# DLRM tower kernel: deeper one-hot ring with an earlier build, and the Vector queue's residual-split and weight-split work moved within each step

A Trainium2 kernel in raw Bass, reviewed for correctness before it was run.

## The reference

~~~python
import numpy as np
import jax
import jax.numpy as jnp
def _softmax(x, axis=-1):
    return jax.nn.softmax(x, axis=axis)
def _gelu(x):
    return jax.nn.gelu(x, approximate=True)
def _silu(x):
    return jax.nn.silu(x)
def _sigmoid(x):
    return jax.nn.sigmoid(x)
def _layernorm(x, axis=-1, eps=1e-05):
    m = jnp.mean(x, axis=axis, keepdims=True)
    v = jnp.var(x, axis=axis, keepdims=True)
    return (x - m) / jnp.sqrt(v + eps)
def _scatter_add(tgt, idx, src, axis=0):
    return tgt.at[idx].add(src)
def _segment_sum(src, seg, n):
    return jax.ops.segment_sum(src, seg, n)
kernel_name = 'mk_dlrm_tower_d1_rec_r8_1a981c'
def setup_inputs(seed: int=0):
    np.random.seed(seed)
    _w = jnp.asarray
    def _rec_inputs():
        import jax
        import jax.numpy as jnp
        _tk = jax.random.key(seed)
        dense_ctx = jax.random.normal(jax.random.fold_in(_tk, 190), (2048, 16), jnp.float32)
        ids = jnp.stack([jax.random.randint(jax.random.fold_in(_tk, 200 + f), (2048,), 0, v, jnp.int32) for f, v in enumerate([125000, 1000, 12500, 12500, 1000, 12500, 12500, 12500, 1000, 1250, 12500, 1250, 1250, 12500, 1250, 125000, 125000, 1000, 1000, 1000, 12500, 1250, 125000, 12500, 1250, 125000, 125000, 1000, 12500, 1000, 1000, 1000, 1250, 1250, 1000, 1250, 1250, 12500, 1000, 1250])], axis=1)
        tbl_0 = 0.05 * jax.random.normal(jax.random.fold_in(_tk, 500 + 0), (125000, 32), jnp.float32)
        tbl_1 = 0.05 * jax.random.normal(jax.random.fold_in(_tk, 500 + 1), (1000, 32), jnp.float32)
        tbl_2 = 0.05 * jax.random.normal(jax.random.fold_in(_tk, 500 + 2), (12500, 32), jnp.float32)
        tbl_3 = 0.05 * jax.random.normal(jax.random.fold_in(_tk, 500 + 3), (12500, 32), jnp.float32)
        tbl_4 = 0.05 * jax.random.normal(jax.random.fold_in(_tk, 500 + 4), (1000, 32), jnp.float32)
        tbl_5 = 0.05 * jax.random.normal(jax.random.fold_in(_tk, 500 + 5), (12500, 32), jnp.float32)
        tbl_6 = 0.05 * jax.random.normal(jax.random.fold_in(_tk, 500 + 6), (12500, 32), jnp.float32)
        tbl_7 = 0.05 * jax.random.normal(jax.random.fold_in(_tk, 500 + 7), (12500, 32), jnp.float32)
        tbl_8 = 0.05 * jax.random.normal(jax.random.fold_in(_tk, 500 + 8), (1000, 32), jnp.float32)
        tbl_9 = 0.05 * jax.random.normal(jax.random.fold_in(_tk, 500 + 9), (1250, 32), jnp.float32)
        tbl_10 = 0.05 * jax.random.normal(jax.random.fold_in(_tk, 500 + 10), (12500, 32), jnp.float32)
        tbl_11 = 0.05 * jax.random.normal(jax.random.fold_in(_tk, 500 + 11), (1250, 32), jnp.float32)
        tbl_12 = 0.05 * jax.random.normal(jax.random.fold_in(_tk, 500 + 12), (1250, 32), jnp.float32)
        tbl_13 = 0.05 * jax.random.normal(jax.random.fold_in(_tk, 500 + 13), (12500, 32), jnp.float32)
        tbl_14 = 0.05 * jax.random.normal(jax.random.fold_in(_tk, 500 + 14), (1250, 32), jnp.float32)
        tbl_15 = 0.05 * jax.random.normal(jax.random.fold_in(_tk, 500 + 15), (125000, 32), jnp.float32)
        tbl_16 = 0.05 * jax.random.normal(jax.random.fold_in(_tk, 500 + 16), (125000, 32), jnp.float32)
        tbl_17 = 0.05 * jax.random.normal(jax.random.fold_in(_tk, 500 + 17), (1000, 32), jnp.float32)
        tbl_18 = 0.05 * jax.random.normal(jax.random.fold_in(_tk, 500 + 18), (1000, 32), jnp.float32)
        tbl_19 = 0.05 * jax.random.normal(jax.random.fold_in(_tk, 500 + 19), (1000, 32), jnp.float32)
        tbl_20 = 0.05 * jax.random.normal(jax.random.fold_in(_tk, 500 + 20), (12500, 32), jnp.float32)
        tbl_21 = 0.05 * jax.random.normal(jax.random.fold_in(_tk, 500 + 21), (1250, 32), jnp.float32)
        tbl_22 = 0.05 * jax.random.normal(jax.random.fold_in(_tk, 500 + 22), (125000, 32), jnp.float32)
        tbl_23 = 0.05 * jax.random.normal(jax.random.fold_in(_tk, 500 + 23), (12500, 32), jnp.float32)
        tbl_24 = 0.05 * jax.random.normal(jax.random.fold_in(_tk, 500 + 24), (1250, 32), jnp.float32)
        tbl_25 = 0.05 * jax.random.normal(jax.random.fold_in(_tk, 500 + 25), (125000, 32), jnp.float32)
        tbl_26 = 0.05 * jax.random.normal(jax.random.fold_in(_tk, 500 + 26), (125000, 32), jnp.float32)
        tbl_27 = 0.05 * jax.random.normal(jax.random.fold_in(_tk, 500 + 27), (1000, 32), jnp.float32)
        tbl_28 = 0.05 * jax.random.normal(jax.random.fold_in(_tk, 500 + 28), (12500, 32), jnp.float32)
        tbl_29 = 0.05 * jax.random.normal(jax.random.fold_in(_tk, 500 + 29), (1000, 32), jnp.float32)
        tbl_30 = 0.05 * jax.random.normal(jax.random.fold_in(_tk, 500 + 30), (1000, 32), jnp.float32)
        tbl_31 = 0.05 * jax.random.normal(jax.random.fold_in(_tk, 500 + 31), (1000, 32), jnp.float32)
        tbl_32 = 0.05 * jax.random.normal(jax.random.fold_in(_tk, 500 + 32), (1250, 32), jnp.float32)
        tbl_33 = 0.05 * jax.random.normal(jax.random.fold_in(_tk, 500 + 33), (1250, 32), jnp.float32)
        tbl_34 = 0.05 * jax.random.normal(jax.random.fold_in(_tk, 500 + 34), (1000, 32), jnp.float32)
        tbl_35 = 0.05 * jax.random.normal(jax.random.fold_in(_tk, 500 + 35), (1250, 32), jnp.float32)
        tbl_36 = 0.05 * jax.random.normal(jax.random.fold_in(_tk, 500 + 36), (1250, 32), jnp.float32)
        tbl_37 = 0.05 * jax.random.normal(jax.random.fold_in(_tk, 500 + 37), (12500, 32), jnp.float32)
        tbl_38 = 0.05 * jax.random.normal(jax.random.fold_in(_tk, 500 + 38), (1000, 32), jnp.float32)
        tbl_39 = 0.05 * jax.random.normal(jax.random.fold_in(_tk, 500 + 39), (1250, 32), jnp.float32)
        _rk = jax.random.fold_in(_tk, 7)
        W_top1 = 0.0354441 * jax.random.normal(jax.random.fold_in(_tk, 801), (796, 512), jnp.float32)
        W_top2 = 0.0441942 * jax.random.normal(jax.random.fold_in(_tk, 802), (512, 256), jnp.float32)
        W_top3 = 0.0625 * jax.random.normal(jax.random.fold_in(_tk, 803), (256, 1), jnp.float32)
        b_top1 = jnp.zeros((512,), jnp.float32)
        b_top2 = jnp.zeros((256,), jnp.float32)
        return (dense_ctx, ids, tbl_0, tbl_1, tbl_2, tbl_3, tbl_4, tbl_5, tbl_6, tbl_7, tbl_8, tbl_9, tbl_10, tbl_11, tbl_12, tbl_13, tbl_14, tbl_15, tbl_16, tbl_17, tbl_18, tbl_19, tbl_20, tbl_21, tbl_22, tbl_23, tbl_24, tbl_25, tbl_26, tbl_27, tbl_28, tbl_29, tbl_30, tbl_31, tbl_32, tbl_33, tbl_34, tbl_35, tbl_36, tbl_37, tbl_38, tbl_39, W_top1, b_top1, W_top2, b_top2, W_top3)
    dense_ctx, ids, tbl_0, tbl_1, tbl_2, tbl_3, tbl_4, tbl_5, tbl_6, tbl_7, tbl_8, tbl_9, tbl_10, tbl_11, tbl_12, tbl_13, tbl_14, tbl_15, tbl_16, tbl_17, tbl_18, tbl_19, tbl_20, tbl_21, tbl_22, tbl_23, tbl_24, tbl_25, tbl_26, tbl_27, tbl_28, tbl_29, tbl_30, tbl_31, tbl_32, tbl_33, tbl_34, tbl_35, tbl_36, tbl_37, tbl_38, tbl_39, W_top1, b_top1, W_top2, b_top2, W_top3 = _rec_inputs()
    def _L0_rec_setup():
        import jax, jax.numpy as jnp
        import numpy as np
        NUM_FIELDS = 40
        _I_IDX, _J_IDX = np.triu_indices(NUM_FIELDS, k=1)
        key = jax.random.key(seed)
        k1, k2 = jax.random.split(key)
        batch, num_fields, embed_dim = (1024, NUM_FIELDS, 32)
        num_interactions = num_fields * (num_fields - 1) // 2
        embeddings = jax.random.normal(k1, (batch, num_fields, embed_dim), dtype=jnp.float32)
        W = jax.random.normal(k2, (num_interactions, embed_dim, embed_dim), dtype=jnp.float32)
        return {'embeddings': embeddings, 'W': W}
    _L0_rec_all = _L0_rec_setup()
    _L0_rec_in = {k: v for k, v in _L0_rec_all.items() if k in ('W',)}
    del _L0_rec_all
    return {'dense_ctx': dense_ctx, 'ids': ids, 'tbl_0': tbl_0, 'tbl_1': tbl_1, 'tbl_2': tbl_2, 'tbl_3': tbl_3, 'tbl_4': tbl_4, 'tbl_5': tbl_5, 'tbl_6': tbl_6, 'tbl_7': tbl_7, 'tbl_8': tbl_8, 'tbl_9': tbl_9, 'tbl_10': tbl_10, 'tbl_11': tbl_11, 'tbl_12': tbl_12, 'tbl_13': tbl_13, 'tbl_14': tbl_14, 'tbl_15': tbl_15, 'tbl_16': tbl_16, 'tbl_17': tbl_17, 'tbl_18': tbl_18, 'tbl_19': tbl_19, 'tbl_20': tbl_20, 'tbl_21': tbl_21, 'tbl_22': tbl_22, 'tbl_23': tbl_23, 'tbl_24': tbl_24, 'tbl_25': tbl_25, 'tbl_26': tbl_26, 'tbl_27': tbl_27, 'tbl_28': tbl_28, 'tbl_29': tbl_29, 'tbl_30': tbl_30, 'tbl_31': tbl_31, 'tbl_32': tbl_32, 'tbl_33': tbl_33, 'tbl_34': tbl_34, 'tbl_35': tbl_35, 'tbl_36': tbl_36, 'tbl_37': tbl_37, 'tbl_38': tbl_38, 'tbl_39': tbl_39, 'W_top1': W_top1, 'b_top1': b_top1, 'W_top2': W_top2, 'b_top2': b_top2, 'W_top3': W_top3, 'L0_rec_W': _L0_rec_in['W']}
def reference(dense_ctx, ids, tbl_0, tbl_1, tbl_2, tbl_3, tbl_4, tbl_5, tbl_6, tbl_7, tbl_8, tbl_9, tbl_10, tbl_11, tbl_12, tbl_13, tbl_14, tbl_15, tbl_16, tbl_17, tbl_18, tbl_19, tbl_20, tbl_21, tbl_22, tbl_23, tbl_24, tbl_25, tbl_26, tbl_27, tbl_28, tbl_29, tbl_30, tbl_31, tbl_32, tbl_33, tbl_34, tbl_35, tbl_36, tbl_37, tbl_38, tbl_39, W_top1, b_top1, W_top2, b_top2, W_top3, L0_rec_W):
    import jax
    import jax.numpy as jnp
    def _L0_rec_ref(embeddings, W):
        import jax, jax.numpy as jnp
        import numpy as np
        NUM_FIELDS = 40
        _I_IDX, _J_IDX = np.triu_indices(NUM_FIELDS, k=1)
        vi = embeddings[:, _I_IDX, :]
        vj = embeddings[:, _J_IDX, :]
        return jnp.einsum('bke,kef,bkf->bk', vi, W, vj)
    e = jnp.stack([tbl_0[ids[:, 0]], tbl_1[ids[:, 1]], tbl_2[ids[:, 2]], tbl_3[ids[:, 3]], tbl_4[ids[:, 4]], tbl_5[ids[:, 5]], tbl_6[ids[:, 6]], tbl_7[ids[:, 7]], tbl_8[ids[:, 8]], tbl_9[ids[:, 9]], tbl_10[ids[:, 10]], tbl_11[ids[:, 11]], tbl_12[ids[:, 12]], tbl_13[ids[:, 13]], tbl_14[ids[:, 14]], tbl_15[ids[:, 15]], tbl_16[ids[:, 16]], tbl_17[ids[:, 17]], tbl_18[ids[:, 18]], tbl_19[ids[:, 19]], tbl_20[ids[:, 20]], tbl_21[ids[:, 21]], tbl_22[ids[:, 22]], tbl_23[ids[:, 23]], tbl_24[ids[:, 24]], tbl_25[ids[:, 25]], tbl_26[ids[:, 26]], tbl_27[ids[:, 27]], tbl_28[ids[:, 28]], tbl_29[ids[:, 29]], tbl_30[ids[:, 30]], tbl_31[ids[:, 31]], tbl_32[ids[:, 32]], tbl_33[ids[:, 33]], tbl_34[ids[:, 34]], tbl_35[ids[:, 35]], tbl_36[ids[:, 36]], tbl_37[ids[:, 37]], tbl_38[ids[:, 38]], tbl_39[ids[:, 39]]], axis=1)
    z = _L0_rec_ref(e, L0_rec_W)
    z = z.reshape(z.shape[0], -1)
    h = jnp.concatenate([z, dense_ctx], axis=1)
    h = jnp.maximum(h @ W_top1 + b_top1, 0.0)
    h = jnp.maximum(h @ W_top2 + b_top2, 0.0)
    y = h @ W_top3
    return y
_drawn_inputs = setup_inputs
def setup_inputs(seed=0):
    import zlib
    import numpy as np
    out = dict(_drawn_inputs(seed))
    spreads = {'b_top1': (0.0, 0.1), 'b_top2': (0.0, 0.1)}
    factors = {}
    for name, (base, spread) in spreads.items():
        noise = np.random.default_rng([zlib.crc32(name.encode()), seed]).standard_normal(out[name].shape)
        drawn = base * np.exp(spread * noise) if base else spread * noise
        out[name] = jnp.asarray(drawn.astype(out[name].dtype))
    for name, factor in factors.items():
        out[name] = (out[name] * factor).astype(out[name].dtype)
    return out
~~~

## The kernel before

This version passed the check below.

~~~python
from contextlib import ExitStack
import numpy as np
import concourse.bass as bass
from concourse import mybir
P = 128
B = 2048
F = 40
D = 32
NS = 4
N = B // NS
NT = N // P
GS = P // D
NG = F // GS
OHG = 2
GG = NG - OHG
PV = 125
SLOT = 4
SPT = D // SLOT
STEPS = [(gs, gd) for gs in range(NG) for gd in range(gs + 1)]
ROW = [g * (g + 1) // 2 for g in range(NG + 1)]
OWN = [(3, 0, 0), (0, 1, 0), (0, 2, 0), (2, 3, 0), (1, 2, 1), (1, 3, 1)]
NJ = len(STEPS)
KT = (NJ + SPT - 1) // SPT
UNITS = [2 if gs != gd else 1 for gs, gd in STEPS]
UOFF = [sum(UNITS[:j]) for j in range(NJ + 1)]
NU = UOFF[-1]
LAST = NJ - 1
H1, H2 = 512, 256
RING = 3
PR = 4
WR = 5
WC = 4
NWC = (NJ + WC - 1) // WC
STAGES = 3
SR = 4
ZC = 3
OR = 4
DENSE = 16
SELW = D + (SPT - 1) * SLOT
ALU = mybir.AluOpType
ACT = mybir.ActivationFunctionType
F32, F32R, BF16, F16, I32 = (mybir.dt.float32, mybir.dt.float32r, mybir.dt.bfloat16, mybir.dt.float16,
                             mybir.dt.int32)
EARLY = 3
EARLY_TURN_AT = {2: 53}
TAKE_AT = [46, 51]
def turn_at(s, j):
    table = FIRST_TURN_AT if is_first(s) else TURN_AT
    return next((g for g in table if table[g] == j), None)
def lookups_at(s, j, kts):
    spread = FIRST_LOOKUP_AT if is_first(s) else LOOKUP_AT
    return [(g, k) for g, (a, b) in enumerate(spread) for k in range(kts[g]) if a + k * (b - a) // kts[g] == j]
def is_first(s):
    return isinstance(s, int) and s == 0
FIRST_TURN_AT = {3: 0, 4: 6, 5: 13, 6: 18, 7: 25, 8: 32, 9: 39}
TURN_AT = {3: 0, 4: 2, 5: 8, 6: 14, 7: 20, 8: 27, 9: 36}
FIRST_LOOKUP_AT = [(40, 46), (47, 52)]
LOOKUP_AT = [(37, 46), (47, 52)]
SPLIT_AT = {c: 8 + 2 * (c - KT) for c in range(KT, NWC)}
MLP_AT = [(3, 8), (9, 14), (15, 20), (21, 27), (28, 31), (31, 34), (34, 36)]
MLP_K = [KT] * (H1 // P) + [H1 // P] * (H2 // P) + [H2 // P]
NM = len(MLP_K)
ZCOPY_AT = 28
def mlp_at(j):
    return [(t, k) for t, (a, b) in enumerate(MLP_AT) for k in range(MLP_K[t])
            if a + k * (b - a) // MLP_K[t] == j]
def ring_slot(u):
    return 1 if u == NU - 1 else u % RING
def unit_before(u):
    return next(v for v in range(u - 1, -NU, -1) if ring_slot(v % NU) == ring_slot(u))
def stack_slot(g):
    return (g - 1) % (SR - 1) if g else SR - 1
def row_before(g):
    return next((back, r) for back, rows in ((0, range(g - 1, -1, -1)), (1, range(NG - 1, -1, -1)))
                for r in rows if stack_slot(r) == stack_slot(g))
def z_tile_done(j):
    return j // SPT if j % SPT == SPT - 1 or j == NJ - 1 else None
def build(nc, vocab, ids_oh, ids_g, ctxT, w_pairs, w1, w2, vecs, consts, tables, scratch,
          w_parts, out):
    kts = [vocab[g * GS] // PV for g in range(OHG)]
    KTM = max(kts)
    OHSTEPS = sum(kts)
    assert all(v == kts[i // GS] * PV for i, v in enumerate(vocab[:OHG * GS]))
    with ExitStack() as ctx:
        def sb(name, shape, dt):
            return ctx.enter_context(nc.sbuf_tensor(name, shape, dt))
        def sem(name):
            return ctx.enter_context(nc.semaphore(name))
        ring = ctx.enter_context(nc.psum_tensor("ring", [P, RING, 2, N], F32))
        zbank = ctx.enter_context(nc.psum_tensor("zbank", [P, N], F32))
        misc = ctx.enter_context(nc.psum_tensor("misc", [P, N], F32))
        wst = sb("wst", [P, WR, GS, P], F32R)
        stack = sb("stack", [P, SR, GS, N], F32R)
        ehi = sb("ehi", [P, N], F32R)
        elo = sb("elo", [P, N], F32R)
        w1s = sb("w1s", [P, KT, H1], F32)
        w2s = sb("w2s", [P, H1 // P, H2], F32)
        vec = sb("vec", [P, 8], F32)
        con = sb("con", [P, consts.shape[1]], F32)
        enat = sb("enat", [P, GG, NT, P], F32)
        eT = sb("eT", [P, NG, N], F32)
        idx = sb("idx", [P, GG, NT, GS], I32)
        idraw = sb("idraw", [P, OHG * GS * B // P], I32)
        idhalf = sb("idhalf", [P, OHG * GS * B // P], F16)
        idb = sb("idb", [P, OHG, GS, N], F16)
        hot = sb("hot", [P, OR, GS, N], BF16)
        tsplit = [sb(f"tsplit{g}", [P, 3, GS, kts[g], D], BF16) for g in range(OHG)]
        prod = sb("prod", [P, PR, 2, N], F32)
        zcur = sb("zcur", [P, ZC, N], F32)
        zprev = sb("zprev", [P, KT, N], F32)
        h1 = sb("h1", [P, H1 // P, N], F32)
        h2 = sb("h2", [P, H2 // P, N], F32)
        yrow = sb("yrow", [1, N], F32)
        dense = sb("dense", [DENSE, N], F32)
        def stage(g):
            return h1[:].rearrange("p k n -> p (k n)")[0:PV, (g % 2) * GS * KTM * D:(g % 2 + 1) * GS * KTM * D]\
                .rearrange("p (f k d) -> p f k d", f=GS, d=D)
        def rest(g):
            return h2[:].rearrange("p k n -> p (k n)")[0:PV, 0:GS * KTM * D].rearrange("p (f k d) -> p f k d", f=GS, d=D)
        def w_raw(c):
            return w1s[0:w_rows(c), c % KT]
        def w_part(c, part):
            return prod[0:w_rows(c), c, part] if c < PR else zprev[0:w_rows(c), part * STAGES + (c - PR) % STAGES]
        def w_rows(c):
            return min(WC, NJ - c * WC) * D
        sel = con[:, 0:SELW]
        dsel = con[0:DENSE, SELW:SELW + GS * D]
        c0 = SELW + GS * D
        vcol = [con[:, c0 + g * KTM:c0 + (g + 1) * KTM] for g in range(OHG)]
        ident = con[:, c0 + OHG * KTM:c0 + OHG * KTM + P]
        b1c, b2c, w3c = vec[:, 0:4], vec[:, 4:6], vec[:, 6:8]
        idraw_in = sem("idraw_in")
        idhalf_ready = sem("idhalf_ready")
        idhalf_out = sem("idhalf_out")
        con_in = sem("con_in")
        vec_in = sem("vec_in")
        wraw_in = [sem(f"wraw_in{c}") for c in range(NWC)]
        w_hi = sem("w_hi")
        w_lo = sem("w_lo")
        w_out = [sem(f"w_out{c}") for c in range(NWC)]
        w_in = [sem(f"w_in{i}") for i in range(WR)]
        elo_ready = sem("elo_ready")
        elo_stacked = sem("elo_stacked")
        stack_in = [sem(f"stack_in{i}") for i in range(SR)]
        w1_in = sem("w1_in")
        w2_in = sem("w2_in")
        table_in = [sem(f"table_in{g}") for g in range(OHG)]
        part_hi = sem("part_hi")
        part_rest = sem("part_rest")
        part_mid = sem("part_mid")
        part_lo = sem("part_lo")
        idb_in = [sem(f"idb_in{g}") for g in range(OHG)]
        idx_in = [sem(f"idx_in{g}") for g in range(GG)]
        gathered = [sem(f"gathered{g}") for g in range(GG)]
        dense_in = sem("dense_in")
        hot_ready = sem("hot_ready")
        hot_used = sem("hot_used")
        turned = sem("turned")
        mlp_ready = sem("mlp_ready")
        et_ready = sem("et_ready")
        ehi_stacked = sem("ehi_stacked")
        mlp_ev = sem("mlp_ev")
        u_ready = sem("u_ready")
        multiplied = sem("multiplied")
        reduced = sem("reduced")
        z_ev = sem("z_ev")
        z_moved = sem("z_moved")
        y_stored = sem("y_stored")
        pool_passed = sem("pool_passed")
        pe_passed = sem("pe_passed")
        def last_dst(t):
            return ring[:, t % RING, 0] if t else misc[:]
        block = ctx.enter_context(nc.Block())
        def stacks(s, g):
            per_slice = sum(stack_slot(r) == stack_slot(g) for r in range(NG))
            return 32 * (s * per_slice + sum(stack_slot(r) == stack_slot(g) for r in range(g + 1)))
        def wait_apart(eng, s, value, passed):
            eng.wait_ge(s, value)
            eng.sem_inc(passed, 1)
        @block.sync
        def _(sp):
            def load_raw(c):
                sp.dma_start(w_raw(c), w_pairs[c * WC * D:c * WC * D + w_rows(c)]).then_inc(wraw_in[c], 16)
            def load_ids_broadcast(s):
                for g in range(OHG):
                    src = scratch.rearrange("(g f s n) -> s g f n", g=OHG, f=GS, s=NS)[s, g]
                    sp.dma_start(idb[:, g], src.partition_broadcast(P)).then_inc(idb_in[g], 16)
            def load_indices(s, g):
                sp.wait_ge(gathered[g - OHG], s * (16 * NT * GS))
                sp.dma_start(idx[:, g - OHG], ids_g[s, :, g - OHG]).then_inc(idx_in[g - OHG], 16)
            def build_stack(s, g):
                slot = stack_slot(g)
                sp.wait_ge(ehi_stacked, s * NG + g + 1)
                sp.dma_start(stack[D:2 * D, slot].bitcast(F32), stack[0:D, slot].bitcast(F32)).then_inc(stack_in[slot], 16)
                sp.wait_ge(elo_stacked, s * NG + g + 1)
                sp.dma_start(stack[3 * D:4 * D, slot].bitcast(F32), stack[2 * D:3 * D, slot].bitcast(F32)).then_inc(stack_in[slot], 16)
            def slice_loads(s, last=False):
                if not last:
                    sp.wait_ge(hot_ready, s * OHSTEPS + OHSTEPS)
                    load_ids_broadcast(s + 1)
                    load_indices(s + 1, OHG)
                if not is_first(s):
                    sp.wait_ge(reduced, s * NU)
                    sp.dma_start(dense[:], ctxT[s]).then_inc(dense_in, 16)
                for j in range(NJ):
                    if is_first(s):
                        for c in SPLIT_AT:
                            if SPLIT_AT[c] == j:
                                store_parts(c)
                    g = turn_at(s, j)
                    if g is not None:
                        build_stack(s, g)
                        if not last:
                            load_indices(s + 1, g)
                if is_first(s):
                    sp.wait_ge(w_lo, NWC)
                    sp.dma_start(w1s[:], w1).then_inc(w1_in, 16)
                    sp.dma_start(w2s[:], w2).then_inc(w2_in, 16)
                if not last:
                    for g in range(EARLY):
                        build_stack(s + 1, g)
            def store_parts(c):
                sp.wait_ge(w_lo, c + 1)
                for part in range(2):
                    n = w_rows(c) // D
                    sp.dma_start(w_parts[c * WC:c * WC + n, part], w_part(c, part)).then_inc(w_out[c], 16)
                if c + KT < NWC:
                    load_raw(c + KT)
            sp.dma_start(idraw[:], ids_oh).then_inc(idraw_in, 16)
            load_raw(0)
            load_raw(1)
            sp.wait_ge(idhalf_ready, 1)
            sp.dma_start(scratch.rearrange("(p n) -> p n", p=P), idhalf[:]).then_inc(idhalf_out, 16)
            sp.dma_start(idx[:, 0], ids_g[0, :, 0]).then_inc(idx_in[0], 16)
            sp.dma_start(con[:], consts).then_inc(con_in, 16)
            load_raw(2)
            load_raw(3)
            sp.wait_ge(idhalf_out, 16)
            load_ids_broadcast(0)
            for c in range(4, KT):
                load_raw(c)
            for c in range(KT):
                store_parts(c)
            sp.dma_start(dense[:], ctxT[0]).then_inc(dense_in, 16)
            for g in range(EARLY):
                build_stack(0, g)
            sp.dma_start(vec[:], vecs).then_inc(vec_in, 16)
            slice_loads(0)
            with sp.Fori(1, NS - 1) as s:
                slice_loads(s)
            slice_loads(NS - 1, last=True)
        @block.gpsimd
        def _(pool):
            def gather_slice(s):
                for g in range(GG):
                    pool.wait_ge(idx_in[g], s * 16 + 16)
                    if not is_first(s):
                        wait_apart(pool, turned, (s - 1) * GG + g + 1, pool_passed)
                    for f in range(GS):
                        for t in range(NT):
                            pool.indirect_dma_start(
                                out=enat[:, g, t, f * D:(f + 1) * D], out_offset=None,
                                in_=tables[(OHG + g) * GS + f],
                                in_offset=bass.IndirectOffsetOnAxis(ap=idx[:, g, t, f:f + 1], axis=0),
                            ).then_inc(gathered[g], 16)
            gather_slice(0)
            with pool.Fori(1, NS) as s:
                gather_slice(s)
        @block.vector
        def _(dve):
            def split_tables(g):
                dve.wait_ge(part_hi, g + 1)
                if g:
                    dve.wait_ge(part_lo, g)
                nc.vector.tensor_tensor(rest(g), stage(g), tsplit[g][0:PV, 0], ALU.subtract).then_inc(part_rest, 1)
                dve.wait_ge(part_mid, g + 1)
                nc.vector.tensor_tensor(tsplit[g][0:PV, 2], rest(g), tsplit[g][0:PV, 1],
                                        ALU.subtract).then_inc(part_lo, 1)
            def build_hot(s, g, k):
                n = sum(kts[:g]) + k
                if k == 0:
                    dve.wait_ge(idb_in[g], s * 16 + 16)
                if n >= OR:
                    dve.wait_ge(hot_used, s * OHSTEPS + (n - OR + 1))
                elif n == 0 and not is_first(s):
                    dve.wait_ge(hot_used, s * OHSTEPS)
                nc.vector.tensor_scalar(hot[0:PV, n % OR], idb[0:PV, g], vcol[g][0:PV, k:k + 1],
                                        None, ALU.is_equal).then_inc(hot_ready, 1)
            def split_w(c):
                dve.wait_ge(w_hi, c + 1)
                if c >= PR + STAGES:
                    dve.wait_ge(w_out[c - STAGES], 16 * 2)
                nc.vector.tensor_tensor(w_part(c, 1).bitcast(F32R), w_raw(c), w_part(c, 0),
                                        ALU.subtract).then_inc(w_lo, 1)
            def low_parts(s, g):
                dve.wait_ge(et_ready, s * NG + g + 1)
                if g or not is_first(s):
                    dve.wait_ge(elo_stacked, s * NG + g)
                nc.vector.tensor_tensor(elo[:], eT[:, g], ehi[:].bitcast(F32),
                                        ALU.subtract).then_inc(elo_ready, 1)
            def multiply(s, last=False):
                for j, (gs, gd) in enumerate(STEPS):
                    if is_first(s):
                        for c in SPLIT_AT:
                            if SPLIT_AT[c] == j:
                                split_w(c)
                    if not last:
                        for g, k in lookups_at(s, j + 1, kts):
                            build_hot(s + 1, g, k)
                    for u in range(UOFF[j], UOFF[j + 1]):
                        dve.wait_ge(u_ready, s * NU + u + 1)
                        if u >= PR or not is_first(s):
                            dve.wait_ge(reduced, s * NU + (u - PR + 1))
                        elif u < PR:
                            dve.wait_ge(w_out[u], 16 * 2)
                        e_d = eT[:, gd:gd + 1, :].to_broadcast([P, 2, N])
                        nc.vector.tensor_tensor(prod[:, u % PR], ring[:, ring_slot(u)], e_d,
                                                ALU.mult).then_inc(multiplied, 1)
                    g = turn_at(s, j)
                    if g is not None:
                        low_parts(s, g)
                    if not last:
                        for g in EARLY_TURN_AT:
                            if EARLY_TURN_AT[g] == j:
                                low_parts(s + 1, g)
                        if j in TAKE_AT:
                            low_parts(s + 1, TAKE_AT.index(j))
            dve.wait_ge(idraw_in, 16)
            nc.vector.tensor_copy(idhalf[:], idraw[:]).then_inc(idhalf_ready, 1)
            for c in range(PR):
                split_w(c)
            for g in range(OHG):
                split_tables(g)
            dve.wait_ge(con_in, 16)
            for g in range(OHG):
                for k in range(kts[g]):
                    build_hot(0, g, k)
                if g == 0:
                    for c in range(PR, KT):
                        split_w(c)
            for g in range(EARLY):
                low_parts(0, g)
            multiply(0)
            with dve.Fori(1, NS - 1) as s:
                multiply(s)
            multiply(NS - 1, last=True)
        @block.scalar
        def _(act):
            def take_group(s, g):
                if not is_first(s):
                    act.wait_ge(multiplied, (s - 1) * NU + UOFF[ROW[NG - 1] + g + 1])
                nc.scalar.activation(ehi[:], misc[:], ACT.Copy)
                nc.scalar.activation(eT[:, g], misc[:], ACT.Copy).then_inc(et_ready, 1)
                back, row = row_before(g)
                if not (back and is_first(s)):
                    act.wait_ge(u_ready, (s - back) * NU + UOFF[ROW[row + 1]])
                act.wait_ge(et_ready, s * NG + g + 1)
                for f in range(GS):
                    cp = nc.scalar.activation(stack[0:D, stack_slot(g), f], eT[f * D:(f + 1) * D, g], ACT.Copy)
                cp.then_inc(ehi_stacked, 1)
                act.wait_ge(elo_ready, s * NG + g + 1)
                for f in range(GS):
                    cp = nc.scalar.activation(stack[2 * D:3 * D, stack_slot(g), f], elo[f * D:(f + 1) * D].bitcast(F32), ACT.Copy)
                cp.then_inc(elo_stacked, 1)
            def load_w(s, j):
                if is_first(s):
                    act.wait_ge(w_out[j // WC], 16 * 2)
                act.dma_start(wst[:, j % WR].bitcast(F32), w_parts[j].partition_broadcast(2)).then_inc(w_in[j % WR], 16)
            def split_w(c):
                act.wait_ge(wraw_in[c], 16)
                if c >= PR + STAGES:
                    act.wait_ge(w_out[c - STAGES], 16 * 2)
                nc.scalar.activation(w_part(c, 0).bitcast(F32R), w_raw(c), ACT.Copy).then_inc(w_hi, 1)
            def take_z(s, k):
                dst = zcur[:, k] if k < ZC else zprev[:, k]
                nc.scalar.activation(dst, zbank[:], ACT.Copy).then_inc(z_ev, 1)
            def take_mlp(t, done, src):
                act.wait_ge(mlp_ready, done + t + 1)
                if t < H1 // P:
                    nc.scalar.activation(h1[:, t], src, ACT.Relu, bias=b1c[:, t:t + 1]).then_inc(mlp_ev, 1)
                elif t < NM - 1:
                    m = t - H1 // P
                    nc.scalar.activation(h2[:, m], src, ACT.Relu, bias=b2c[:, m:m + 1]).then_inc(mlp_ev, 1)
                else:
                    nc.scalar.activation(yrow[:], src[0:1], ACT.Copy).then_inc(mlp_ev, 1)
            def store_y(s):
                act.wait_ge(mlp_ev, s * NM + NM)
                act.dma_start(out[s], yrow[:]).then_inc(y_stored, 16)
            def slice_copies(s, last=False):
                if not is_first(s):
                    act.wait_ge(reduced, s * NU)
                    take_z(s - 1, KT - 1)
                for j in range(NJ):
                    if is_first(s):
                        for c in SPLIT_AT:
                            if SPLIT_AT[c] == j:
                                split_w(c)
                    if j + WR < NJ or not last:
                        act.wait_ge(u_ready, s * NU + UOFF[j + 1])
                        load_w(s + (j + WR) // NJ, (j + WR) % NJ)
                    k = z_tile_done(j - 1) if j else None
                    if k is not None:
                        act.wait_ge(reduced, s * NU + UOFF[j])
                        take_z(s, k)
                    g = turn_at(s, j)
                    if g is not None:
                        act.wait_ge(turned, s * GG + (g - OHG + 1))
                        take_group(s, g)
                    for g in EARLY_TURN_AT:
                        if EARLY_TURN_AT[g] == j and not last:
                            act.wait_ge(turned, (s + 1) * GG + (g - OHG + 1))
                            take_group(s + 1, g)
                    if not is_first(s):
                        for t, k in mlp_at(j):
                            if k == MLP_K[t] - 1:
                                take_mlp(t, (s - 1) * NM, misc[:])
                                if t == NM - 1:
                                    store_y(s - 1)
                    if j == ZCOPY_AT:
                        if is_first(s):
                            for c in range(NWC - STAGES, NWC):
                                act.wait_ge(w_out[c], 16 * 2)
                        act.wait_ge(z_ev, s * KT + ZC)
                        nc.scalar.activation(zprev[:, 0:ZC], zcur[:], ACT.Copy).then_inc(z_moved, 1)
                    if j in TAKE_AT and not last:
                        g = TAKE_AT.index(j)
                        act.wait_ge(hot_used, (s + 1) * OHSTEPS + sum(kts[:g + 1]))
                        take_group(s + 1, g)
            for g in range(OHG):
                for f in range(GS):
                    act.dma_start(stage(g)[:, f], tables[g * GS + f].rearrange("(p k) d -> p k d", k=kts[g]))\
                       .then_inc(table_in[g], 16)
            for c in range(PR):
                split_w(c)
            for g in range(OHG):
                act.wait_ge(table_in[g], 16 * GS)
                nc.scalar.activation(tsplit[g][0:PV, 0], stage(g), ACT.Copy).then_inc(part_hi, 1)
                act.wait_ge(part_rest, g + 1)
                nc.scalar.activation(tsplit[g][0:PV, 1], rest(g), ACT.Copy).then_inc(part_mid, 1)
            for g in range(1, GG):
                act.dma_start(idx[:, g], ids_g[0, :, g]).then_inc(idx_in[g], 16)
            for c in range(PR, KT):
                split_w(c)
            for g in range(EARLY):
                if g < OHG:
                    act.wait_ge(hot_used, sum(kts[:g + 1]))
                else:
                    act.wait_ge(turned, g - OHG + 1)
                take_group(0, g)
                if g == 0:
                    for j in range(WR):
                        load_w(0, j)
            slice_copies(0)
            act.wait_ge(vec_in, 16)
            with act.Fori(1, NS - 1) as s:
                slice_copies(s)
            slice_copies(NS - 1, last=True)
            act.wait_ge(reduced, NS * NU)
            take_z(NS - 1, KT - 1)
            for t in range(NM):
                take_mlp(t, (NS - 1) * NM, last_dst(t))
            store_y(NS - 1)
            act.wait_ge(y_stored, NS * 16)
        @block.tensor
        def _(pe):
            def look_up(s, g, k):
                n = sum(kts[:g]) + k
                if k == 0 and is_first(s):
                    pe.wait_ge(part_lo, g + 1)
                pe.wait_ge(hot_ready, s * OHSTEPS + n + 1)
                for part in range(3):
                    for f in range(GS):
                        mm = nc.tensor.matmul(misc[f * D:(f + 1) * D], tsplit[g][0:PV, part, f, k],
                                              hot[0:PV, n % OR, f], start=(k == 0 and part == 0),
                                              stop=(k == kts[g] - 1 and part == 2))
                mm.then_inc(hot_used, 1)
            def turn(s, g):
                pe.wait_ge(gathered[g - OHG], s * (16 * NT * GS) + 16 * NT * GS)
                for t in range(NT):
                    mm = nc.tensor.transpose(misc[:, t * P:(t + 1) * P], enat[:, g - OHG, t], ident)
                mm.then_inc(turned, 1)
            def make_unit(s, u):
                j = next(i for i in range(NJ) if UOFF[i + 1] > u)
                gs, gd = STEPS[j]
                h = u - UOFF[j]
                if h == 0:
                    if gd == 0:
                        pe.wait_ge(stack_in[stack_slot(gs)], stacks(s, gs))
                    pe.wait_ge(w_in[j % WR], (s * (NJ // WR) + j // WR + 1) * 16)
                v = unit_before(u)
                if v >= 0 or not is_first(s):
                    pe.wait_ge(multiplied, s * NU + v + 1)
                if gs != gd:
                    parts = [(2 * h + i, i) for i in range(2)]
                else:
                    parts = [(a, i) for i in range(2) for a in sorted({a for a, d, half in OWN if half == i})]
                for n, (a, i) in enumerate(parts):
                    mm = nc.tensor.matmul(ring[:, ring_slot(u), i], wst[:, j % WR, a], stack[:, stack_slot(gs), a],
                                          start=(n == 0 or parts[n - 1][1] != i),
                                          stop=(n == len(parts) - 1 or parts[n + 1][1] != i))
                mm.then_inc(u_ready, 1)
            def reduce(s, j):
                gs, gd = STEPS[j]
                k, m = j // SPT, j % SPT
                pick = sel[:, SELW - D - m * SLOT:SELW - m * SLOT]
                if m == 0 and (k or not is_first(s)):
                    pe.wait_ge(z_ev, s * KT + k)
                in_tile = range(k * SPT, j)
                last = z_tile_done(j) is not None
                if last and k == KT - 1:
                    if is_first(s):
                        pe.wait_ge(dense_in, 16)
                    else:
                        wait_apart(pe, dense_in, s * 16 + 16, pe_passed)
                    for a in range(GS):
                        nc.tensor.matmul(zbank[a * D:(a + 1) * D], dsel[:, a * D:(a + 1) * D], dense[:],
                                         start=False, stop=(gs == gd and a >= 2), skip_group_check=True)
                u = UOFF[j]
                if gs != gd:
                    for h in range(2):
                        pe.wait_ge(multiplied, s * NU + u + h + 1)
                        for i in range(2):
                            a = 2 * h + i
                            fresh = m == 0 or (a >= 2 and all(STEPS[q][0] == STEPS[q][1] for q in in_tile))
                            mm = nc.tensor.matmul(zbank[a * D:(a + 1) * D], pick, prod[:, (u + h) % PR, i],
                                                  start=fresh, stop=last, skip_group_check=True)
                        mm.then_inc(reduced, 1)
                else:
                    pe.wait_ge(multiplied, s * NU + u + 1)
                    for i in range(2):
                        mm = nc.tensor.matmul(zbank[i * D:(i + 1) * D], pick, prod[:, u % PR, i],
                                              start=(m == 0), stop=last, skip_group_check=True)
                    mm.then_inc(reduced, 1)
            def mlp(s, t, k, dst):
                if t < H1 // P:
                    if t == 0 and k == 0:
                        pe.wait_ge(z_moved, s + 1)
                    if t == 0 and k >= ZC:
                        pe.wait_ge(z_ev, s * KT + k + 1)
                    w, x = w1s[:, k, t * P:(t + 1) * P], zprev[:, k]
                elif t < NM - 1:
                    if k == 0:
                        pe.wait_ge(mlp_ev, s * NM + H1 // P)
                    m = t - H1 // P
                    w, x = w2s[:, k, m * P:(m + 1) * P], h1[:, k]
                else:
                    if k == 0:
                        pe.wait_ge(mlp_ev, s * NM + NM - 1)
                    w, x, dst = w3c[:, k:k + 1], h2[:, k], dst[0:1]
                mm = nc.tensor.matmul(dst, w, x, start=(k == 0), stop=(k == MLP_K[t] - 1))
                if k == MLP_K[t] - 1:
                    mm.then_inc(mlp_ready, 1)
            def slice_steps(s, last=False):
                misc_free = (et_ready, s * NG + EARLY)
                for j in range(NJ):
                    if j < LAST:
                        make_unit(s, UOFF[j + 1])
                    elif not last:
                        make_unit(s + 1, 0)
                    if j:
                        reduce(s, j - 1)
                    elif not is_first(s):
                        reduce(s - 1, LAST)
                    if j < LAST and UNITS[j + 1] == 2:
                        make_unit(s, UOFF[j + 1] + 1)
                    g = turn_at(s, j)
                    if g is not None:
                        pe.wait_ge(*misc_free)
                        turn(s, g)
                        misc_free = (et_ready, s * NG + g + 1)
                    for g in EARLY_TURN_AT:
                        if EARLY_TURN_AT[g] == j and not last:
                            pe.wait_ge(*misc_free)
                            turn(s + 1, g)
                            misc_free = (et_ready, (s + 1) * NG + g + 1)
                    if not is_first(s):
                        for t, k in mlp_at(j):
                            if k == 0:
                                pe.wait_ge(*misc_free)
                                misc_free = (mlp_ev, (s - 1) * NM + t + 1)
                            mlp(s - 1, t, k, misc[:])
                    if not last:
                        for g, k in lookups_at(s, j, kts):
                            if k == 0:
                                pe.wait_ge(*misc_free)
                                misc_free = (et_ready, (s + 1) * NG + g + 1)
                            look_up(s + 1, g, k)
                    elif LAST - KT < j < LAST:
                        if j == LAST - KT + 1:
                            pe.wait_ge(*misc_free)
                        mlp(s, 0, j - (LAST - KT + 1), last_dst(0))
            pe.wait_ge(con_in, 16)
            for g in range(EARLY):
                if g:
                    pe.wait_ge(et_ready, g)
                if g < OHG:
                    for k in range(kts[g]):
                        look_up(0, g, k)
                else:
                    make_unit(0, 0)
                    turn(0, g)
            slice_steps(0)
            pe.wait_ge(w1_in, 16)
            pe.wait_ge(w2_in, 16)
            pe.wait_ge(vec_in, 16)
            with pe.Fori(1, NS - 1) as s:
                slice_steps(s)
            slice_steps(NS - 1, last=True)
            reduce(NS - 1, LAST)
            for t in range(NM):
                if t == 1:
                    pe.wait_ge(multiplied, NS * NU)
                if t > RING:
                    pe.wait_ge(mlp_ev, (NS - 1) * NM + t - RING + 1)
                for k in range(0 if t else KT - 1, MLP_K[t]):
                    mlp(NS - 1, t, k, last_dst(t))
def field_order(vocab):
    small = sorted((f for f in range(F) if vocab[f] % PV == 0), key=lambda f: (vocab[f], f))[:OHG * GS]
    return small + [f for f in range(F) if f not in small]
def pair_index(i, j):
    return i * (2 * F - i - 1) // 2 + (j - i - 1)
def lay_out_pairs(W, order):
    def mat(src, dst):
        return W[pair_index(src, dst)] if src < dst else W[pair_index(dst, src)].T
    pairs = np.zeros((NJ, D, GS, GS, D), W.dtype)
    for j, (gs, gd) in enumerate(STEPS):
        for a in range(GS):
            for b in range(GS):
                if gs != gd or any((a, b) == own[:2] for own in OWN):
                    pairs[j, :, a, b] = mat(order[gs * GS + a], order[gd * GS + b])
    return pairs.reshape(NJ * D, GS * P)
def top_rows(order):
    rows = np.zeros((P, KT), np.int64)
    for j, (gs, gd) in enumerate(STEPS):
        k, m = j // SPT, j % SPT
        for a in range(GS):
            for q in range(GS):
                if gs != gd:
                    pair = (order[gs * GS + a], order[gd * GS + q])
                elif any((q, a) == own[1:] for own in OWN):
                    source = next(own[0] for own in OWN if (q, a) == own[1:])
                    pair = (order[gs * GS + source], order[gs * GS + q])
                else:
                    continue
                rows[a * D + m * SLOT + q, k] = pair_index(min(pair), max(pair))
    for a in range(GS):
        for r in range(SLOT):
            rows[a * D + (SPT - 1) * SLOT + r, KT - 1] = F * (F - 1) // 2 + a * SLOT + r
    return rows
def constants(kts):
    KTM = max(kts)
    sel = np.zeros((P, SELW), np.float32)
    sel[np.arange(P), SELW - D + np.arange(P) // D] = 1
    dsel = np.zeros((P, GS * D), np.float32)
    for r in range(DENSE):
        dsel[r, (r // SLOT) * D + (SPT - 1) * SLOT + r % SLOT] = 1
    vcol = np.zeros((P, len(kts), KTM), np.float32)
    for g, k in enumerate(kts):
        vcol[:, g, :k] = np.arange(P)[:, None] * k + np.arange(k)
    return np.concatenate([sel, dsel, vcol.reshape(P, -1), np.eye(P, dtype=np.float32)], axis=1)
def kernel(dense_ctx, ids, W_top1, b_top1, W_top2, b_top2, W_top3, L0_rec_W, **tables):
    import numpy as _np
    import concourse.bacc as _bacc
    from concourse import mybir as _mybir
    from concourse.bass_utils import run_bass_kernel_spmd as _run
    tabs = [_np.asarray(tables[f"tbl_{f}"]) for f in range(F)]
    order = field_order([t.shape[0] for t in tabs])
    vocab = [tabs[f].shape[0] for f in order]
    kts = [vocab[g * GS] // PV for g in range(OHG)]
    idT = _np.asarray(ids).T[order]
    noh = OHG * GS
    w_pairs = lay_out_pairs(_np.asarray(L0_rec_W), order)
    arrays = {
        "ids_oh": idT[:noh].reshape(P, -1),
        "ids_g": idT[noh:].reshape(GG, GS, NS, NT, P).transpose(2, 4, 0, 3, 1),
        "ctxT": _np.asarray(dense_ctx).reshape(NS, N, DENSE).transpose(0, 2, 1),
        "w_pairs": w_pairs,
        "w1": _np.asarray(W_top1)[top_rows(order)],
        "w2": _np.asarray(W_top2).reshape(H1 // P, P, H2).transpose(1, 0, 2),
        "vecs": _np.concatenate([_np.asarray(x).reshape(-1, P).T for x in (b_top1, b_top2, W_top3)], axis=1),
        "consts": constants(kts),
    }
    for i, f in enumerate(order):
        arrays[f"table{i}"] = tabs[f]
    arrays = {k: _np.ascontiguousarray(v) for k, v in arrays.items()}
    nc = _bacc.Bacc("TRN2", target_bir_lowering=False, num_devices=1)
    ap = {k: nc.dram_tensor(k, v.shape, _mybir.dt.from_np(v.dtype), kind="ExternalInput").ap()
          for k, v in arrays.items()}
    scratch = nc.dram_tensor("scratch", (noh * B,), F16, kind="Internal").ap()
    w_parts = nc.dram_tensor("w_parts", (NJ, 2, D, GS * P), F32, kind="Internal").ap()
    out = nc.dram_tensor("y", (NS, 1, N), F32, kind="ExternalOutput").ap()
    build(nc, vocab, ap["ids_oh"], ap["ids_g"], ap["ctxT"], ap["w_pairs"], ap["w1"], ap["w2"], ap["vecs"],
          ap["consts"], [ap[f"table{i}"] for i in range(F)], scratch, w_parts, out)
    r = _run(nc, [arrays], core_ids=[0])
    return r.results[0]["y"].reshape(B, 1)
~~~

## The change

The change takes Vector-engine side work off the path between a unit's matmuls and its multiply. One-hot tiles are built two steps ahead of their lookups, in a ring deepened from 4 to 6 slots. The residual split of a freshly turned group now runs after the first multiply of the following step, and the first slice's weight splits run at the end of their step. Results are meant to stay the same, with fewer stalls between PE, ScalarE and VectorE.

~~~diff
--- before.py
+++ after.py
@@ -33,16 +33,17 @@
 NWC = (NJ + WC - 1) // WC
 STAGES = 3
 SR = 4
 ZC = 3
-OR = 4
+OR = 6
 DENSE = 16
 SELW = D + (SPT - 1) * SLOT
 ALU = mybir.AluOpType
 ACT = mybir.ActivationFunctionType
 F32, F32R, BF16, F16, I32 = (mybir.dt.float32, mybir.dt.float32r, mybir.dt.bfloat16, mybir.dt.float16,
                              mybir.dt.int32)
 EARLY = 3
+HOT_LEAD = 2
 EARLY_TURN_AT = {2: 53}
 TAKE_AT = [46, 51]
 def turn_at(s, j):
     table = FIRST_TURN_AT if is_first(s) else TURN_AT
@@ -299,14 +300,10 @@
                 nc.vector.tensor_tensor(elo[:], eT[:, g], ehi[:].bitcast(F32),
                                         ALU.subtract).then_inc(elo_ready, 1)
             def multiply(s, last=False):
                 for j, (gs, gd) in enumerate(STEPS):
-                    if is_first(s):
-                        for c in SPLIT_AT:
-                            if SPLIT_AT[c] == j:
-                                split_w(c)
                     if not last:
-                        for g, k in lookups_at(s, j + 1, kts):
+                        for g, k in lookups_at(s, j + HOT_LEAD, kts):
                             build_hot(s + 1, g, k)
                     for u in range(UOFF[j], UOFF[j + 1]):
                         dve.wait_ge(u_ready, s * NU + u + 1)
                         if u >= PR or not is_first(s):
@@ -315,17 +312,22 @@
                             dve.wait_ge(w_out[u], 16 * 2)
                         e_d = eT[:, gd:gd + 1, :].to_broadcast([P, 2, N])
                         nc.vector.tensor_tensor(prod[:, u % PR], ring[:, ring_slot(u)], e_d,
                                                 ALU.mult).then_inc(multiplied, 1)
-                    g = turn_at(s, j)
-                    if g is not None:
-                        low_parts(s, g)
-                    if not last:
-                        for g in EARLY_TURN_AT:
-                            if EARLY_TURN_AT[g] == j:
-                                low_parts(s + 1, g)
-                        if j in TAKE_AT:
-                            low_parts(s + 1, TAKE_AT.index(j))
+                        if u == UOFF[j]:
+                            g = turn_at(s, j - 1)
+                            if g is not None:
+                                low_parts(s, g)
+                            if not last:
+                                for g in EARLY_TURN_AT:
+                                    if EARLY_TURN_AT[g] == j - 1:
+                                        low_parts(s + 1, g)
+                                if j - 1 in TAKE_AT:
+                                    low_parts(s + 1, TAKE_AT.index(j - 1))
+                    if is_first(s):
+                        for c in SPLIT_AT:
+                            if SPLIT_AT[c] == j:
+                                split_w(c)
             dve.wait_ge(idraw_in, 16)
             nc.vector.tensor_copy(idhalf[:], idraw[:]).then_inc(idhalf_ready, 1)
             for c in range(PR):
                 split_w(c)
~~~

## The check

The check is the build for the chip, then a run in the instruction-level simulator with its race detector on. The run must end, and the outputs must be finite and agree with the reference within bounds. The ways it can end:

A. it passes
B. a data race: two accesses to the same memory (SBUF, PSUM or DRAM) that nothing orders, a PSUM bank conflict among them
C. a semaphore race: a wait that different increments can meet, or an increment or clear that is not ordered with a wait and can change what the wait sees
D. deadlock or hang: instructions wait on each other for ever, whether the build finds the cycle, the simulator stops, or the run times out
E. NaN or inf turns up in an output or on the way
F. wrong values: finite, but they differ from the reference by more than the check allows
G. a read of memory that was never written or still holds another tile's data, or an access out of bounds
H. the build refuses the kernel: no space, an operand or instruction that the hardware rules do not allow, or a check of the builder such as low-precision accumulation
I. the chip stops the program with an error

## The review, before the run

Geometry: NJ=55, NU=100, kts=[8,8] (twelve vocabularies of 1000), OHSTEPS=16, NWC=14. Only DVE program order and `OR` change.

**Moved `low_parts` (deadlock).** This place deserves the least trust.
- ACT's `take_group` at step j blocks on `elo_ready`. DVE now supplies it only after unit UOFF[j+1].
- That multiply needs `u_ready` for UOFF[j+1], which PE makes at the start of its step j, before the turn.
- It also needs `reduced` of unit UOFF[j+1]-4, at latest the first unit of step j-1. PE's `reduce(s, j - 1)` supplies it, also before the turn.
- If j-1 is a multiple of 8, that reduce waits on `z_ev`. ACT's `take_z` ran in step j-1, so it is available (turn 25: `reduce(24)` needs z_ev 3, given at ACT step 24).
- `w_in` for step j+1 was issued at ACT step j-4.
- `et_ready` is raised before ACT blocks, so PE's `misc_free` waits do not depend on the later split.

**Coverage of the shift.** Turns fall at 0..39, takes at 46 and 51, the early turn at 53. With j-1 they land at 1..40, 47, 52 and 54, so none falls off the end. j=0 looks up -1 and finds nothing. Step 54 has one unit, 99, and `u == UOFF[j]` still fires there.

**Stack deadlines.** Tightest row starts: turn 5 at 13 (first slice) is split in step 14; row 5's first unit is made in PE step 14 and waits on `stack_in`. Unit 14 is diagonal and was made in PE step 13, so DVE and ACT can finish the split and copies while PE waits. Group 0 is split at 47 and needed at PE step 54. Group 2 is split at 54 and needed at step 2 of the next slice.

**Moved `split_w`.** It waits for `w_hi` from ACT step j. At j=14, ACT first has to leave step 13's `take_group(0, 5)`, which needs the split after DVE's first unit of step 14. A split at the start of step 14 would have closed a cycle; at the end it does not. At 18, ACT splits chunk 12 before its take, so DVE's end of 18 is reachable and group 6 follows in 19. SP's order (build 5, store 10; store 12, build 6) matches. `w_out[c - STAGES]` guards the zprev slots, and ACT waits for chunks 11..13 at `ZCOPY_AT` before writing zprev.

**One-hot ring.** Writer `n % OR` and reader `n % OR` agree. `n >= OR` waits for lookup n-6. Slice entry n=0 waits for all earlier lookups, covering n=1..5.
- Lookups in PE step p may need the first multiply of step p, so a build at DVE step L(n)-2 requires L(n)-L(n-6) ≥ 3.
- First slice, L = 40,40,41,42,43,43,44,45,47,47,48,48,49,50,50,51. The smallest gap is n=14: 50-47=3. n=6 gives 4.
- Later slices start 37..44; the minimum is again n=14 with 3.
- For n=14, lookup 8 also needs `et_ready` of the next group 0, raised at ACT step 46 before its elo wait.
- The prologue at n=15 needs ten lookups used; PE's second group needs only `et_ready` 1 besides `part_lo` 2 and `hot_ready`, which come from earlier DVE work. Safe.
- `idb` is refilled only after all 16 `hot_ready`.

**Races.** `elo` is guarded by `elo_stacked`, `ehi` by `elo_ready`, and eT overwrites by `multiplied`. eT's first use in a multiply is step (g,g), after the `et_ready` wait in the split. Ring, zbank and misc accesses are unchanged. Each moved semaphore still has a single producer and monotonic values.

**Space.** `hot` grows by 8 KiB per partition. All tensors sum to about 203,300 bytes. The Trainium skill's SBUF page gives about 208 KiB (212,992 bytes) usable on trn2, so it fits. A 192 KiB limit would refuse it, but that is the trn1 figure.

**Numerics.** No operand or dtype changes.

A 88%, B 2%, C 1%, D 4%, E 0.5%, F 1%, G 0.5%, H 2.5%, I 0.5%.

Forecast: A

## The result

The version passed the check.

## An earlier try

An earlier version of this change deadlocked:

~~~text
DeadlockException: Deadlock detected!
simulate(): machine quiescent with 9 timeline(s) still parked — deadlock:
  core 0 I-1353: parked on SemWait { wait: SyncWait { sync_type: semaphore, id: 119, ant_name: Some("w_hi"), wait_mode: sem_ge_imm, wait_value: Some(11), wait_reg: None }, receive_overhead_ns: 11 }
  core 0 I-138: parked on SemWait { wait: SyncWait { sync_type: semaphore, id: 141, ant_name: Some("elo_stacked"), wait_mode: sem_ge_imm, wait_value: Some(6), wait_reg: None }, receive_overhead_ns: 0 }
  core 0 I-2770: parked on SemWait { wait: SyncWait { sync_type: semaphore, id: 140, ant_name: Some("elo_ready"), wait_mode: sem_ge_imm, wait_value: Some(6), wait_reg: None }, receive_overhead_ns: 8 }
  core 0 I-2771: parked on DeviceAcquire { device: Engine { engine: Activation, component: WAIT_STAGE }, role: OTHER, parts: DeviceParts { mask: 65535, mode: 0 } }
  core 0 I-2772: parked on DeviceAcquire { device: Engine { engine: Activation, component: WAIT_STAGE }, role: OTHER, parts: DeviceParts { mask: 65535, mode: 0 } }
  core 0 I-2773: parked on DeviceAcquire { device: Engine { engine: Activation, component: WAIT_STAGE }, role: OTHER, parts: DeviceParts { mask: 65535, mode: 0 } }
[cut]
~~~

From that version to this one:

~~~diff
--- before.py
+++ after.py
@@ -301,10 +301,6 @@
                                         ALU.subtract).then_inc(elo_ready, 1)
             def multiply(s, last=False):
                 for j, (gs, gd) in enumerate(STEPS):
-                    if is_first(s):
-                        for c in SPLIT_AT:
-                            if SPLIT_AT[c] == j:
-                                split_w(c)
                     if not last:
                         for g, k in lookups_at(s, j + HOT_LEAD, kts):
                             build_hot(s + 1, g, k)
@@ -327,6 +323,10 @@
                                         low_parts(s + 1, g)
                                 if j - 1 in TAKE_AT:
                                     low_parts(s + 1, TAKE_AT.index(j - 1))
+                    if is_first(s):
+                        for c in SPLIT_AT:
+                            if SPLIT_AT[c] == j:
+                                split_w(c)
             dve.wait_ge(idraw_in, 16)
             nc.vector.tensor_copy(idhalf[:], idraw[:]).then_inc(idhalf_ready, 1)
             for c in range(PR):
~~~

## Which parts matter

Each of these was run through the same check:

- the change without its part at lines 37 to 37 (from `OR = 4`) of the kernel before: deadlocked ("DeadlockException: Deadlock detected! / simulate(): machine quiescent with 14 timeline(s) still parked — deadlock: /   core 0 I-1588: parked on SemWait { wait: SyncWait { sync_type: semaphore, id: 174, ant_name: Some("hot_used"), wait_mode: sem_ge_imm, wait_value: Some(25), wait_reg: None }, receive_overhead_ns: 7 }")
- the change without its part at lines 303 to 308 (from `if is_first(s):`) of the kernel before: failed with a data race ("RaceCondition: Single-core race (core 0) / WRITE(zprev) without proper synchronization with prior op WRITE(zprev) which is DVE instruction #47, but this WRITE is only synchronized with DVE instructions through #45. / Prior Instruction I-1312 : DVE TensorTensor wait:S[w_out4]>=32 out=[dt.float32r@zprev_set+1536:[[3584, 128], [1, 512]]] in=[dt.float32@w1s_set:[[3584, 128], [1, 512]], dt.float32@zprev_set:[[3584, 128], [1, 512]]] op=AluOpType.subtract  update:S[w_lo]++1")

## Why

Apart from the ring slot that each one-hot tile uses, the change leaves every operand alone. What it moves is the order of work on one in-order queue, the Vector queue (DVE), so the question is whether any moved wait now stands ahead of something its own producer needs.

**Residual split, one step later.** On ScalarE (ACT), `take_group` contains `act.wait_ge(elo_ready, s * NG + g + 1)`, so ACT sits at step j until DVE has done `low_parts`, now after the first multiply of step j+1.
- That multiply needs its unit. PE makes it with `make_unit(s, UOFF[j + 1])`, before `turn` in step j.
- It also needs `reduced`. For g=5 (turn at 13) the unit is UOFF[14]=24, and the wait reaches unit 20, in step 12. PE reduces step 12 in its step 13, also before the turn.
- ACT raises `et_ready` before it blocks, so PE's `misc_free` wait does not hang on the split. `ehi` and `elo` stay guarded by `elo_ready` and `elo_stacked`.

**Weight split at the end of the step.** `SPLIT_AT` puts chunk 10 at step 14, and `FIRST_TURN_AT` puts turn 5 at step 13. This is the only split step that follows a first-slice turn step directly.
- On ACT, `take_group(0, 5)` in step 13 comes before `split_w(10)` in step 14.
- In the earlier try, DVE's `split_w(10)` stood at the head of step 14, before the first multiply and `low_parts(0, 5)`.
- So DVE waited for ACT's later split, while ACT waited for DVE's later `low_parts`. The message shows both: `w_hi` at 11 is c=10, and `elo_ready` at 6 is g=5.
- Moving the block to the end of the step is the whole difference between that version and this one.

**Ring of six.** A build for a lookup at PE step L runs at the head of DVE step L-2 and, for `n >= OR`, waits for `hot_used` of the lookup `OR` places earlier.
- PE's lookups in step p stand after `make_unit(s, UOFF[j + 1] + 1)`. When both steps have two units, that needs the first multiply of step p. The two lookups must therefore lie at least three steps apart.
- With `OR = 4`, the first slice's first shortfall is n=12: lookup 12 is at 49 and lookup 8 at 47.
- DVE at the head of step 47 waits for 16 + 9 = 25. In PE's step 47, lookup 8 stands after unit 88, which shares a ring slot with unit 85, the first multiply of DVE's step 47. That multiply is behind the wait.
- The run without the `OR` part deadlocked with `hot_used` at 25.
- With six slots the smallest gap is n=14: 50 - 47 = 3.

**The run without lines 303 to 308.** It keeps the old split at the head beside the new one at the end, so each of chunks 7 to 13 is split twice. It also goes back to a lead of one. The prior write named waits on `w_out4` and writes at offset 1536, which is `split_w(7)` into zprev row 3. A second `split_w(7)` on the same queue, with no wait on the first, fits the message, but the later writer is not printed.

**Not settled.** A lead of two with five slots, a lead of one with six slots and a single weight split, and the residual move alone were not run. No run shows a time.

## On a chip

The pass says nothing of the gain. The Trainium skill's SBUF page says Vector copies and `tensor_scalar` in 2-port modes can lock GpSimd out of descriptor writing, so the moved one-hot builds may delay the gathers differently on a chip. That is a matter of time, and no chip run is shown.

## The review in hindsight

The forecast was right. Two steps decided it, and both match the runs shown above. "A split at the start of step 14 would have closed a cycle; at the end it does not" is the earlier try's deadlock, with the same group and chunk. The rule "requires L(n)-L(n-6) ≥ 3", redone with 4 in place of 6, first fails at n=12 and gives the printed `hot_used` value of 25.

There is one slip. "Unit 14 is diagonal" mixes numberings: step 14 is the diagonal step and its only unit is 24. The argument stands, because unit 24 is made in PE step 13. The review did not say that the old split block's removal must go with its new copy, which a run with both copies showed.

## What to carry to other kernels

When work moves later on an in-order queue, look at every wait that now stands ahead of it, and check whether that wait's producer is itself waiting for the moved work. Here one step of `SPLIT_AT` next to one step of `FIRST_TURN_AT` was enough for a deadlock. When tiles are built earlier, recount the ring: the slot's last reader must not stand behind a wait that needs the builder's next instructions, and four slots failed where six held.
